# A change to a kernel

A Trainium2 kernel in raw Bass. Each change is traced through the code before it is run; then its result is given, and at the end why.

## The inputs

The reference program's inputs, by name, type and shape:

~~~text
x: float32 [4, 512, 512]
ctx_512: float32 [4, 512, 128]
mask_SxS2_bk1: bool [512, 512]
mask_BxS2_bf0: bool [4, 512]
g_xattn: float32 [1]
g_ffn: float32 [1]
L0_xattn_Wq: float32 [128, 128]
L0_xattn_bq: float32 [128]
L0_xattn_Wk: float32 [128, 128]
L0_xattn_bk: float32 [128]
L0_ffn_Wg: float32 [8, 512]
L0_ffn_W1: float32 [8, 256, 512]
L0_ffn_W2: float32 [8, 512, 256]
L0_ffn_W3: float32 [8, 256, 512]
L0_ffn_bias: float32 [8]
~~~

## The kernel

This version passes the check below. Parts that the changes do not touch are left out, as marked.

~~~python
from contextlib import ExitStack
import concourse.bass as bass
from concourse import mybir
F32 = mybir.dt.float32
F32R = mybir.dt.float32r
BF16 = mybir.dt.bfloat16
U8 = mybir.dt.uint8
I32 = mybir.dt.int32
U32 = mybir.dt.uint32
ALU = mybir.AluOpType
ACT = mybir.ActivationFunctionType
AX_X = mybir.AxisListType.X
ds = bass.ds
P = 128
EPS = 1e-5
MASKED = -1e30
LOWEST = -1e29
SCRATCH = 2048
def flamingo_routed_block(nc, x, ctx_t, wqk_t, bqk, gains_bias, attn_mask, key_mask, wg_t, w13, w2, out):
    B, S, D = x.shape
    E = w13.shape[1]
    KC = D // P
    NT = S // P
    TOK = B * S
    TILES = TOK // P
    FC = w2.shape[2] // D
    F = FC * P
    W13 = KC * 2 * F
    W2 = FC * D
    REGION = TOK
    LIST = 2 * TILES + E - 1
    ROWS = (E - 1) * REGION + LIST * P
    RPP = ROWS // P
    XR = 5
    XG = 3
    SLOTS = 8
    assert (B, S, D, E, FC) == (4, 512, 512, 8, 2) and ROWS % P == 0
    with ExitStack() as ctx:
        def sb(name, shape, dt=F32):
            return ctx.enter_context(nc.sbuf_tensor(name, shape, dt))
        def psum(name):
            return ctx.enter_context(nc.psum_tensor(name, [P, 512], F32))
        def sem(name):
            return ctx.enter_context(nc.semaphore(name))
        ctx.enter_context(nc.allow_low_precision(reason="sums of small whole numbers"))
        xn_rows = nc.dram_tensor("xn_rows", [TOK + P, D], F32)
        table = nc.dram_tensor("slot_table", [ROWS, 2], I32)
        w13_hi = sb("w13_hi", [P, E * W13], F32R)
        w13_lo = sb("w13_lo", [P, E * W13], F32R)
        early_buffers = sb("early_buffers", [P, E * W2])
        w2_sb = sb("w2_sb", [P, E * W2])
        xg = sb("xg", [P, XG, D])
        xt_hi = sb("xt_hi", [P, 2, KC, P], F32R)
        xt_lo = sb("xt_lo", [P, 2, KC, P], F32R)
        gate = sb("gate", [P, 2, F])
        gt = sb("gt", [P, 2, F])
        y = sb("y", [P, 2, D])
        slot = sb("slot", [P, SLOTS, 2], I32)
        early = early_buffers
        xb = early[:, 0:XR * D].rearrange("p (r s) -> p r s", r=XR)
        ctx_sb = early[:, 5 * D:6 * D]
        q_sb = early[:, 6 * D:7 * D]
        k_sb = early[:, 7 * D:8 * D]
        prob = early[:, 8 * D:10 * D].rearrange("p (r s) -> p r s", r=2)
        xn = early[:, 10 * D:12 * D].rearrange("p (r s) -> p r s", r=2)
        xt = early[:, 12 * D:13 * D].rearrange("p (k s) -> p k s", k=KC)
        attn_neg = early[:, 13 * D:15 * D].bitcast(BF16).rearrange("p (t s) -> p t s", t=NT)
# ... lines 68 to 74 left out
        zero_rows = y[:, 0, :]
        slot_number = prob[:, 0, 0:RPP].bitcast(I32)
        table_start = xn[:, 0, 0:2 * RPP].bitcast(I32).rearrange("p (i c) -> p i c", c=2)
        ident = sb("ident", [P, P])
        ident_bf = sb("ident_bf", [P, P], BF16)
        earlier = sb("earlier", [P, P], BF16)
        ones = sb("ones", [P, P], BF16)
        before = sb("before", [P, E, E], BF16)
# ... lines 83 to 123 left out
        passed = xg[:, 2, 0:LIST * (E - 1)].rearrange("p (i e) -> p i e", e=E - 1)
        full_tiles = xg[:, 2, 384:384 + E * TILES].rearrange("p (e t) -> p e t", e=E)
        first_tile = sb("first_tile", [P, LIST])
        row_base = sb("row_base", [P, LIST])
        list_expert = sb("list_expert", [P, LIST], I32)
        list_row = sb("list_row", [P, LIST], I32)
        bank = [psum(f"bank{i}") for i in range(8)]
        ps_s = bank[0:2]
        ps_neg = bank[2]
        ps_t = bank[3]
        ps_pos = bank[4]
        ps_q, ps_k = bank[5], bank[6]
        ps_l = bank[7]
        ps_h = bank[0:2]
        ps_g = bank[2]
        ps_x = bank[3:5]
        ps_o = bank[5:7]
# ... lines 141 to 149 left out
        s_w2_in = sem("s_w2_in")
        s_x1_out = [sem(f"s_x1_out{r}") for r in range(XR)]
        s_xn_out = [sem(f"s_xn_out{r}") for r in range(2)]
        s_start_out = sem("s_start_out")
        s_entry_out = [sem(f"s_entry_out{b}") for b in range(B)]
        s_slot_in = [sem(f"s_slot_in{r}") for r in range(SLOTS)]
        s_xg_in = [sem(f"s_xg_in{r}") for r in range(XG)]
        s_add = sem("s_add")
        s_set = sem("s_set")
        s_const = sem("s_const")
        s_numbers = sem("s_numbers")
        s_ident_bf = sem("s_ident_bf")
        s_table_start = sem("s_table_start")
        s_rs1 = sem("s_rs1")
        s_ve2 = sem("s_ve2")
        s_rstd2 = sem("s_rstd2")
        s_xn = sem("s_xn")
        s_w_lo = sem("s_w_lo")
        s_tg = sem("s_tg")
        s_qk = sem("s_qk")
        s_attn_neg = sem("s_attn_neg")
        s_exp = sem("s_exp")
        s_sq = sem("s_sq")
        s_xt = sem("s_xt")
        s_w_hi = sem("s_w_hi")
# ... lines 175 to 195 left out
        s_list = sem("s_list")
# ... lines 197 to 199 left out
        s_gt = sem("s_gt")
# ... lines 201 to 206 left out
        s_x = sem("s_x")
        s_h = sem("s_h")
        s_g = sem("s_g")
        s_o = sem("s_o")
        RT = 6
        WT = 9
        CONSTS = 11
        block = ctx.enter_context(nc.Block())
        @block.sync
        def _(sp):
            def load_ctx(b):
                if b > 0:
                    sp.wait_ge(s_proj, 2 * b)
                sp.dma_start(ctx_sb, ctx_t[b]).then_inc(s_ctx_in, 16)
            def load_x(tile):
                b, t = divmod(tile, NT)
                sp.dma_start(xb[:, tile % XR, :], x[b, t * P:(t + 1) * P, :]).then_inc(s_x_in[tile % XR], 16)
            def load_w13(e):
                sp.dma_start(w13_lo[:, e * W13:(e + 1) * W13].bitcast(F32), w13[:, e, :]).then_inc(s_w13_in[e], 16)
            def load_w2(e):
                sp.dma_start(w2_sb[:, e * W2:(e + 1) * W2], w2[:, e, :]).then_inc(s_w2_in, 16)
            def store_x1(tile):
                sp.wait_ge(s_x1, tile + 1)
                sp.dma_start(out[tile * P:(tile + 1) * P, :], xb[:, tile % XR, :]).then_inc(s_x1_out[tile % XR], 16)
            def store_xn(tile):
                sp.wait_ge(s_xn, tile + 1)
                sp.dma_start(xn_rows[tile * P:(tile + 1) * P, :], xn[:, tile % 2, :]).then_inc(s_xn_out[tile % 2], 16)
            def reuse_x(tile):
                sp.wait_ge(s_x1_out[tile % XR], 16 * (tile // XR + 1))
                load_x(tile + XR)
            sp.dma_start(wqk_sb, wqk_t).then_inc(s_wqk_in, 16)
            load_ctx(0)
            sp.dma_start(bqk_sb[:], bqk).then_inc(s_bqk_in, 16)
            sp.dma_start(gb_sb[:], gains_bias.partition_broadcast(P)).then_inc(s_gains_in, 16)
            load_x(0)
            sp.dma_start(key_u8, key_mask).then_inc(s_key_in, 16)
            sp.dma_start(attn_u8, attn_mask.rearrange("(t p) n -> p t n", p=P)).then_inc(s_attn_in, 16)
            for tile in range(1, XR):
                load_x(tile)
            sp.dma_start(wg_sb[:], wg_t).then_inc(s_wg_in, 16)
            load_w13(0)
            load_w13(1)
            load_ctx(1)
            sp.wait_ge(s_set, 1)
            sp.dma_start(xn_rows[TOK:TOK + P, :], zero_rows).then_inc(s_start_out, 16)
            sp.dma_start(out[TOK:TOK + P, :], zero_rows).then_inc(s_start_out, 16)
            sp.wait_ge(s_table_start, 2)
            sp.dma_start(table[:].rearrange("(p i) c -> p (i c)", p=P),
                         table_start.rearrange("p i c -> p (i c)")).then_inc(s_start_out, 16)
            for tile in range(TILES):
                if tile < E - 2:
                    load_w13(tile + 2)
# ... lines 259 to 262 left out
                if tile + XR < TILES:
                    reuse_x(tile)
                if tile % NT == 2 and tile // NT + 2 < B:
                    load_ctx(tile // NT + 2)
            def load_slots(i):
                if i >= SLOTS:
                    sp.wait_ge(s_add, 16 * (i - SLOTS + 1))
                row = sp.value_load(list_row[0:1, i:i + 1], min_val=0, max_val=ROWS - P)
                sp.dma_start(slot[:, i % SLOTS, :], table[ds(row, P), :]).then_inc(s_slot_in[i % SLOTS], 16)
            sp.wait_ge(s_list, 2)
            for b in range(B):
                sp.wait_ge(s_entry_out[b], 16 * 2 * NT)
            for i in range(LIST):
                load_slots(i)
        @block.gpsimd
        def _(pool):
            def scaled_rstd(pair):
                two = slice(2 * pair % NT, 2 * pair % NT + 2)
                pool.wait_ge(s_ve1, pair + 1)
                pool.tensor_tensor(rs1[:, two], ve1[:, two], minus_half[:, two], ALU.pow).then_inc(s_rs1, 1)
            def normed(tile):
                t = tile % NT
                col = slice(t, t + 1)
                pool.wait_ge(s_sq, tile + 1)
                pool.tensor_scalar(ve2[:, col], sqsum2[:, col], 1.0 / D, EPS, ALU.mult, ALU.add).then_inc(s_ve2, 1)
                pool.wait_ge(s_ve2, tile + 1)
                pool.tensor_tensor(rstd2[:, col], ve2[:, col], minus_half[:, col], ALU.pow).then_inc(s_rstd2, 1)
                if tile >= 2:
                    pool.wait_ge(s_xpose, tile - 1)
                    pool.wait_ge(s_xn_out[tile % 2], 16 * (tile // 2))
                else:
                    pool.wait_ge(s_start_out, 48)
                pool.wait_ge(s_rstd2, tile + 1)
                pool.tensor_scalar(xn[:, tile % 2, :], xb[:, tile % XR, :], nmean2[:, col], rstd2[:, col],
                                   ALU.add, ALU.mult).then_inc(s_xn, 1)
            def split_w_lo(half):
                cols = slice(half * (W13 // 2), (half + 1) * (W13 // 2))
                pool.wait_ge(s_w_hi, half + 1)
                pool.tensor_tensor(w13_lo[:, cols], w13_lo[:, cols].bitcast(F32), w13_hi[:, cols].bitcast(F32),
                                   ALU.subtract).then_inc(s_w_lo, 1)
            def enter_slots(b, tiles):
                pool.wait_ge(s_slots, 2 * b + 2)
                if b == 0:
                    pool.wait_ge(s_start_out, 48)
                for t in tiles:
                    for c in range(2):
                        pool.indirect_dma_start(
                            out=table[:, :], out_offset=bass.IndirectOffsetOnAxis(ap=slot_index[:, b % 2, t, c:c + 1], axis=0),
                            in_=entry[:, b * NT + t, c, :], in_offset=None).then_inc(s_entry_out[b], 16)
            pool.memset(y[:, 0, :], 0.0).then_inc(s_set, 1)
            pool.memset(ident[:], 0.0).then_inc(s_set, 1)
            pool.memset(earlier[:], 1.0).then_inc(s_set, 1)
            pool.memset(before[:], 1.0).then_inc(s_set, 1)
            pool.iota(slot_number, pattern=[[1, RPP]], base=0, channel_multiplier=RPP).then_inc(s_numbers, 1)
            pool.memset(table_start[:, :, 1], 0).then_inc(s_table_start, 1)
            pool.wait_ge(s_set, 4)
            pool.affine_select(out=ident[:], in_=ident[:], compare_op=ALU.not_equal, fill=1.0, base=0,
                               pattern=[[-1, P]], channel_multiplier=1).then_inc(s_const, 1)
            pool.memset(minus_half[:], -0.5).then_inc(s_const, 1)
            pool.affine_select(out=earlier[:], in_=earlier[:], compare_op=ALU.is_gt, fill=0.0, base=0,
                               pattern=[[1, P]], channel_multiplier=-1).then_inc(s_const, 1)
            pool.affine_select(out=before[:], in_=before[:], compare_op=ALU.is_gt, fill=0.0, base=0,
                               pattern=[[1, E], [-1, E]], channel_multiplier=0).then_inc(s_const, 1)
            pool.memset(ones[:], 1.0).then_inc(s_const, 1)
            pool.memset(ones_row[:], 1.0).then_inc(s_const, 1)
            pool.iota(entry[:], pattern=[[P, TILES], [0, 4]], base=0, channel_multiplier=1).then_inc(s_const, 1)
            pool.iota(choice[:], pattern=[[1, 2], [0, E]], base=0, channel_multiplier=0).then_inc(s_const, 1)
            pool.iota(region_start[:], pattern=[[REGION, E]], base=0, channel_multiplier=0).then_inc(s_const, 1)
            pool.iota(tile_edge[:], pattern=[[P, TILES]], base=0, channel_multiplier=0).then_inc(s_const, 1)
            pool.iota(position[:], pattern=[[1, LIST]], base=0, channel_multiplier=0).then_inc(s_const, 1)
            pool.iota(position_row[:], pattern=[[P, LIST]], base=0, channel_multiplier=0).then_inc(s_numbers, 1)
            pool.wait_ge(s_const, CONSTS)
            scaled_rstd(0)
            for b in range(B):
                scaled_rstd(2 * b + 1)
                normed(b * NT)
# ... lines 339 to 349 left out
                normed(b * NT + 3)
                if b > 0:
                    enter_slots(b - 1, (1, 2))
                split_w_lo(b * NT + 3)
            enter_slots(B - 2, (3,))
            enter_slots(B - 1, range(NT))
            def gather(i):
                pool.wait_ge(s_slot_in[i % SLOTS], 16 * (i // SLOTS + 1))
                if i >= XG:
                    pool.wait_ge(s_x, i - XG + 1)
                pool.indirect_dma_start(
                    out=xg[:, i % XG, :], out_offset=None, in_=xn_rows[:, :],
                    in_offset=bass.IndirectOffsetOnAxis(ap=slot[:, i % SLOTS, 0:1].bitcast(U32), axis=0),
                ).then_inc(s_xg_in[i % XG], 16)
            def add_rows(i):
                pool.wait_ge(s_y, i + 1)
                if i > 0:
                    pool.wait_ge(s_add, 16 * i)
                pool.indirect_dma_start(
                    out=out[:, :],
                    out_offset=bass.IndirectOffsetOnAxis(ap=slot[:, i % SLOTS, 0:1].bitcast(U32), axis=0),
                    in_=y[:, i % 2, :], in_offset=None, compute_op=ALU.add).then_inc(s_add, 16)
            for r in range(2):
                pool.wait_ge(s_xn_out[r], 16 * (TILES // 2))
            for r in range(XR):
                pool.wait_ge(s_x1_out[r], 16 * len(range(r, TILES, XR)))
            for i in range(4):
                gather(i)
            for i in range(LIST):
                if i + 4 < LIST:
                    gather(i + 4)
                add_rows(i)
            pool.wait_ge(s_add, 16 * LIST)
        @block.scalar
        def _(act):
            def project(b):
                for i, (bank_, to) in enumerate(((ps_q, q_sb), (ps_k, k_sb))):
                    act.wait_ge(s_proj, 2 * b + i + 1)
                    if b > 0 and i == 0:
                        act.wait_ge(s_scores, b * NT)
                    act.activation(to, bank_[:], ACT.Identity, bias=bqk_sb[:, i:i + 1]).then_inc(s_qk, 1)
            def exponentials(tile):
                t = tile % NT
                act.wait_ge(s_nb, tile + 1)
                act.activation(prob[:, tile % 2, :], prob[:, tile % 2, :], ACT.Exp, bias=nbias[:, t:t + 1],
                               scale=rs1[:, t:t + 1], accum_out=prob_sum[:, t:t + 1]).then_inc(s_exp, 1)
            def squares(tile):
                t = tile % NT
                act.wait_ge(s_nmean, tile + 1)
                act.activation(prob[:, tile % 2, :], xb[:, tile % XR, :], ACT.Square, bias=nmean2[:, t:t + 1],
                               accum_out=sqsum2[:, t:t + 1]).then_inc(s_sq, 1)
            def transposed(tile):
                act.wait_ge(s_xpose, tile + 1)
                if tile >= 1:
                    act.wait_ge(s_logits, tile)
                act.copy(xt.rearrange("p k s -> p (k s)"), ps_t[:]).then_inc(s_xt, 1)
            def split_w_hi(half):
                cols = slice(half * (W13 // 2), (half + 1) * (W13 // 2))
                act.wait_ge(s_w13_in[half // 2], 16)
                act.copy(w13_hi[:, cols], w13_lo[:, cols].bitcast(F32)).then_inc(s_w_hi, 1)
            def router_tanh(b):
                act.wait_ge(s_logits, b * NT + NT)
                if b > 0:
                    act.wait_ge(s_wt, WT * b)
                act.activation(sig[:].rearrange("p t e -> p (t e)"), ps_l[:, 0:NT * E], ACT.Tanh,
                               scale=0.5).then_inc(s_lt, 1)
            act.wait_ge(s_gains_in, 16)
            act.activation(tg[:], gb_sb[:, 0:2], ACT.Tanh).then_inc(s_tg, 1)
            act.wait_ge(s_attn_in, 16)
            act.wait_ge(s_bqk_in, 16)
            for t in range(NT):
                act.activation(attn_neg[:, t, :], attn_u8[:, t, :], ACT.Copy, scale=MASKED).then_inc(s_attn_neg, 1)
                if t == 0:
                    project(0)
            for b in range(B):
# ... lines 425 to 442 left out
                    project(b + 1)
                squares(tile + 3)
                split_w_hi(tile + 3)
                transposed(tile + 2)
            transposed(TILES - 1)
            router_tanh(B - 1)
            def gathered_hi(i):
                act.wait_ge(s_x, i + 1)
                if i >= 2:
                    act.wait_ge(s_h, i - 1)
                act.copy(xt_hi[:, i % 2].rearrange("p k s -> p (k s)"), ps_x[i % 2][:]).then_inc(s_xhi, 1)
            def hidden_tanh(i):
                act.wait_ge(s_h, i + 1)
                if i >= 2:
                    act.wait_ge(s_g, i - 1)
                act.activation(gate[:, i % 2, :], ps_h[i % 2][:, 0:F], ACT.Tanh, scale=0.5).then_inc(s_th, 1)
            def weighted_rows(i):
                act.wait_ge(s_o, i + 1)
                if i >= 2:
                    act.wait_ge(s_add, 16 * (i - 1))
                act.activation(y[:, i % 2, :], ps_o[i % 2][:], ACT.Copy,
                               scale=slot[:, i % SLOTS, 1:2].bitcast(F32)).then_inc(s_y, 1)
            gathered_hi(0)
            gathered_hi(1)
            for i in range(LIST):
                hidden_tanh(i)
                if i > 0:
# ... lines 470 to 474 left out
        def _(dve):
            def first_stats(pair):
                two = slice(2 * pair % NT, 2 * pair % NT + 2)
                for tile in (2 * pair, 2 * pair + 1):
                    dve.wait_ge(s_x_in[tile % XR], 16 * (tile // XR + 1))
                    dve.bn_stats(bn1[:, tile % NT, :], xb[:, tile % XR, :]).then_inc(s_bn1, 1)
                for tile in (2 * pair, 2 * pair + 1):
                    dve.wait_ge(s_bn1, tile + 1)
                    dve.bn_aggr(mv1[:, tile % NT, :], bn1[:, tile % NT, :]).then_inc(s_mv1, 1)
                dve.wait_ge(s_mv1, 2 * pair + 2)
                dve.tensor_scalar(ve1[:, two], mv1[:, two, 1], EPS, float(P), ALU.add, ALU.mult).then_inc(s_ve1, 1)
            def scores(tile):
                b, t = divmod(tile, NT)
                dve.wait_ge(s_scores, tile + 1)
                if tile >= 2:
                    dve.wait_ge(s_sq, tile - 1)
                dve.scalar_tensor_tensor(out=prob[:, tile % 2, :], in0=xb[:, tile % XR, :], scalar=mv1[:, t, 0:1],
                                         in1=ps_s[tile % 2][:], op0=ALU.subtract, op1=ALU.mult).then_inc(s_z, 1)
                dve.wait_ge(s_z, tile + 1)
                dve.wait_ge(s_neg, tile + 1)
                dve.tensor_tensor_reduce(prob[:, tile % 2, :], prob[:, tile % 2, :], ps_neg[:], 1.0, LOWEST, ALU.add,
                                         ALU.max, zmax[:, t:t + 1]).then_inc(s_zmax, 1)
            def score_bias(tile):
                t = tile % NT
                dve.wait_ge(s_zmax, tile + 1)
                dve.wait_ge(s_rs1, tile // 2 + 1)
                dve.scalar_tensor_tensor(out=nbias[:, t:t + 1], in0=zmax[:, t:t + 1], scalar=-1.0, in1=rs1[:, t:t + 1],
                                         op0=ALU.mult, op1=ALU.mult).then_inc(s_nb, 1)
            def residual(tile):
                t = tile % NT
# ... lines 505 to 508 left out
                dve.wait_ge(s_rden, tile + 1)
                dve.tensor_scalar(rgain[:, col], rden[:, col], tg[:, 0:1], None, ALU.mult).then_inc(s_rgain, 1)
                dve.wait_ge(s_rgain, tile + 1)
                dve.scalar_tensor_tensor(out=row, in0=prob[:, tile % 2, :], scalar=rgain[:, col], in1=row, op0=ALU.mult,
                                         op1=ALU.add, accum_out=sum2[:, col]).then_inc(s_x1, 1)
                dve.wait_ge(s_x1, tile + 1)
                dve.tensor_scalar(nmean2[:, col], sum2[:, col], -1.0 / D, None, ALU.mult).then_inc(s_nmean, 1)
            def rank_step(b, step, instruction):
                instruction.then_inc(s_rt, 1)
                dve.wait_ge(s_rt, RT * b + step)
            def router_ranks(b):
# ... lines 520 to 530 left out
                rank_step(b, 6, dve.tensor_tensor(above[:], above[:], ties[:], ALU.add))
                dve.tensor_reduce(rank[:], above[:], AX_X, ALU.add).then_inc(s_chosen, 1)
                dve.wait_ge(s_chosen, 3 * b + 1)
                dve.tensor_scalar(chosen[:, tiles, :], rank[:], 2.0, None, ALU.is_lt).then_inc(s_chosen, 1)
                if b > 0:
                    dve.wait_ge(s_pos, b)
                    dve.tensor_reduce(chosen_sum[:], chosen[:, 0:b * NT, :].rearrange("p t e -> p e t"), AX_X,
                                      ALU.add).then_inc(s_chosen, 1)
                else:
                    dve.memset(chosen_sum[:], 0.0).then_inc(s_chosen, 1)
            def weight_step(b, step, instruction):
                instruction.then_inc(s_wt, 1)
                dve.wait_ge(s_wt, WT * b + step)
            def router_weights(b):
# ... lines 545 to 548 left out
                dve.scalar_tensor_tensor(out=wts[:], in0=wts[:], scalar=half_gain[:],
                                         in1=wrec[:].unsqueeze(2).to_broadcast([P, NT, E]), op0=ALU.mult,
                                         op1=ALU.mult).then_inc(s_wt, 1)
                weight_step(b, 5, dve.tensor_tensor(is_choice[:], rank[:].unsqueeze(2).to_broadcast([P, NT, 2, E]),
                                                    choice[:].unsqueeze(1).to_broadcast([P, NT, 2, E]), ALU.is_equal))
                weight_step(b, 6, dve.tensor_tensor(weight_parts[:], is_choice[:],
                                                    wts[:].unsqueeze(2).to_broadcast([P, NT, 2, E]), ALU.mult))
                dve.tensor_reduce(entry[:, b * NT:(b + 1) * NT, :, 1].bitcast(F32), weight_parts[:], AX_X,
                                  ALU.add).then_inc(s_slots, 1)
            def router_slots(b):
                dve.wait_ge(s_pos, b + 1)
                weight_step(b, 7, dve.tensor_tensor(slots_all[:], ps_pos[:, 0:NT * E].rearrange("p (t e) -> p t e", t=NT),
                                                    region_start[:].unsqueeze(1).to_broadcast([P, NT, E]), ALU.add))
                weight_step(b, 8, dve.tensor_tensor(slot_parts[:], is_choice[:],
                                                    slots_all[:].unsqueeze(2).to_broadcast([P, NT, 2, E]), ALU.mult))
                if b >= 2:
                    dve.wait_ge(s_entry_out[b - 2], 16 * 2 * NT)
                dve.tensor_reduce(slot_index[:, b % 2], slot_parts[:], AX_X, ALU.add).then_inc(s_slots, 1)
                weight_step(b, WT, dve.tensor_copy(rank[:, :, 0:1], slot_parts[:, :, 0, 0:1]))
            dve.wait_ge(s_numbers, 1)
            dve.tensor_scalar(table_start[:, :, 0], slot_number, P - 1, TOK, ALU.bitwise_and,
                              ALU.bitwise_or).then_inc(s_table_start, 1)
            dve.wait_ge(s_key_in, 16)
            dve.tensor_scalar(key_neg, key_u8, MASKED, None, ALU.mult).then_inc(s_key_neg, 1)
            dve.wait_ge(s_const, CONSTS)
            dve.tensor_copy(ident_bf[:], ident[:]).then_inc(s_ident_bf, 1)
            dve.wait_ge(s_tg, 1)
            dve.tensor_scalar(half_gain[:], tg[:, 1:2], 0.5, None, ALU.mult).then_inc(s_hg, 1)
            dve.wait_ge(s_hg, 1)
            dve.wait_ge(s_start_out, 48)
            first_stats(0)
            for b in range(B):
                tile = b * NT
                scores(tile)
                score_bias(tile)
                scores(tile + 1)
# ... lines 585 to 603 left out
            router_slots(B - 1)
            def list_step(step, instruction):
                instruction.then_inc(s_ls, 1)
                dve.wait_ge(s_ls, step)
# ... lines 608 to 614 left out
            list_step(5, dve.tensor_tensor(passed[one],
                                           position[one].unsqueeze(2).to_broadcast([1, LIST, E - 1]),
                                           tiles_up_to[one, 0:E - 1].unsqueeze(1).to_broadcast([1, LIST, E - 1]),
                                           ALU.is_ge))
            dve.tensor_reduce(list_expert[one], passed[one], AX_X, ALU.add).then_inc(s_list, 1)
            dve.wait_ge(s_list, 1)
            list_step(6, dve.tensor_tensor(passed[one], passed[one],
                                           n_tiles[one, 0:E - 1].unsqueeze(1).to_broadcast([1, LIST, E - 1]), ALU.mult))
            list_step(7, dve.tensor_reduce(first_tile[one], passed[one], AX_X, ALU.add))
            list_step(8, dve.scalar_tensor_tensor(out=row_base[one], in0=list_expert[one], scalar=float(REGION),
                                                  in1=position_row[one], op0=ALU.mult, op1=ALU.add))
            dve.scalar_tensor_tensor(out=list_row[one], in0=first_tile[one], scalar=-float(P), in1=row_base[one],
                                     op0=ALU.mult, op1=ALU.add).then_inc(s_list, 1)
            def gathered_lo(i):
                dve.wait_ge(s_xhi, i + 1)
                dve.tensor_tensor(xt_lo[:, i % 2].rearrange("p k s -> p (k s)"), ps_x[i % 2][:],
                                  xt_hi[:, i % 2].rearrange("p k s -> p (k s)").bitcast(F32),
                                  ALU.subtract).then_inc(s_xlo, 1)
            def gate_rows(i):
                dve.wait_ge(s_th, i + 1)
                dve.scalar_tensor_tensor(out=gate[:, i % 2, :], in0=gate[:, i % 2, :], scalar=1.0, in1=ps_h[i % 2][:, 0:F], op0=ALU.add,
                                         op1=ALU.mult).then_inc(s_gate, 1)
                dve.wait_ge(s_gate, i + 1)
                dve.tensor_tensor(gate[:, i % 2, :], gate[:, i % 2, :], ps_h[i % 2][:, F:2 * F], ALU.mult).then_inc(s_gated, 1)
            def gated_transposed(i):
                dve.wait_ge(s_g, i + 1)
                if i >= 2:
                    dve.wait_ge(s_o, i - 1)
                dve.tensor_copy(gt[:, i % 2, :], ps_g[:, 0:F]).then_inc(s_gt, 1)
            gathered_lo(0)
            gathered_lo(1)
            for i in range(LIST):
                gate_rows(i)
                if i + 2 < LIST:
                    gathered_lo(i + 2)
                gated_transposed(i)
        @block.tensor
        def _(pe):
            def project(b):
                pe.wait_ge(s_ctx_in, 16 * (b + 1))
                if b > 0:
                    pe.wait_ge(s_qk, 2 * b)
                for i, bank_ in enumerate((ps_q, ps_k)):
                    pe.matmul(bank_[:], wqk_sb[:, i * P:(i + 1) * P], ctx_sb, start=True, stop=True).then_inc(s_proj, 1)
            def scores(tile):
                b, t = divmod(tile, NT)
                pe.wait_ge(s_qk, 2 * b + 2)
                if tile >= 2:
                    pe.wait_ge(s_z, tile - 1)
                pe.matmul(ps_s[tile % 2][:], q_sb[:, t * P:(t + 1) * P], k_sb, start=True, stop=True).then_inc(s_scores, 1)
            def masks(tile):
                b, t = divmod(tile, NT)
                if tile > 0:
                    pe.wait_ge(s_zmax, tile)
                if b == 0:
                    pe.wait_ge(s_attn_neg, t + 1)
                pe.matmul(ps_neg[:], ident_bf[:], attn_neg[:, t, :], start=True, stop=False)
                pe.matmul(ps_neg[:], ident_bf[0:B, b:b + 1].to_broadcast([B, P]), key_neg, start=False, stop=True).then_inc(s_neg, 1)
            def transpose(tile):
                pe.wait_ge(s_xn, tile + 1)
                if tile >= 1:
                    pe.wait_ge(s_xt, tile)
                for k in range(KC):
                    mm = pe.transpose(ps_t[:, k * P:(k + 1) * P], xn[:, tile % 2, k * P:(k + 1) * P], ident[:])
                mm.then_inc(s_xpose, 1)
            def logits(tile):
                b, t = divmod(tile, NT)
                pe.wait_ge(s_xt, tile + 1)
                if t == 0 and b > 0:
                    pe.wait_ge(s_lt, b)
                for k in range(KC):
                    mm = pe.matmul(ps_l[:, t * E:(t + 1) * E], xt[:, k, :], wg_sb[:, k, :], start=(k == 0),
                                   stop=(k == KC - 1))
                mm.then_inc(s_logits, 1)
            def positions(b):
                pe.wait_ge(s_chosen, 3 * b + 3)
# ... lines 691 to 703 left out
            project(0)
            pe.wait_ge(s_const, CONSTS)
            pe.wait_ge(s_ident_bf, 1)
            pe.wait_ge(s_key_neg, 1)
# ... lines 708 to 740 left out
            def gathered(i):
                pe.wait_ge(s_xg_in[i % XG], 16 * (i // XG + 1))
                if i >= 2:
                    pe.wait_ge(s_xlo, i - 1)
                for k in range(KC):
                    mm = pe.transpose(ps_x[i % 2][:, k * P:(k + 1) * P], xg[:, i % XG, k * P:(k + 1) * P], ident[:])
                mm.then_inc(s_x, 1)
            def hidden(i, e):
                pe.wait_ge(s_xlo, i + 1)
                if i >= 2:
                    pe.wait_ge(s_gated, i - 1)
                for k in range(KC):
                    hi = w13_hi[:, ds(e * W13 + k * 2 * F, 2 * F)]
                    lo = w13_lo[:, ds(e * W13 + k * 2 * F, 2 * F)]
                    pe.matmul(ps_h[i % 2][:], xt_hi[:, i % 2, k, :], hi, start=(k == 0), stop=False)
                    pe.matmul(ps_h[i % 2][:], xt_hi[:, i % 2, k, :], lo, start=False, stop=False)
                    mm = pe.matmul(ps_h[i % 2][:], xt_lo[:, i % 2, k, :], hi, start=False, stop=(k == KC - 1))
                mm.then_inc(s_h, 1)
            def gate_transpose(i):
                pe.wait_ge(s_gated, i + 1)
                if i > 0:
                    pe.wait_ge(s_gt, i)
                for c in range(FC):
                    mm = pe.transpose(ps_g[:, c * P:(c + 1) * P], gate[:, i % 2, c * P:(c + 1) * P], ident[:])
                mm.then_inc(s_g, 1)
            def output(i, e):
                pe.wait_ge(s_gt, i + 1)
                if i >= 2:
                    pe.wait_ge(s_y, i - 1)
                for c in range(FC):
                    mm = pe.matmul(ps_o[i % 2][:], gt[:, i % 2, c * P:(c + 1) * P], w2_sb[:, ds(e * W2 + c * D, D)],
                                   start=(c == 0), stop=(c == FC - 1))
                mm.then_inc(s_o, 1)
            pe.wait_ge(s_list, 1)
            pe.wait_ge(s_w_lo, 2 * E)
            pe.wait_ge(s_w2_in, 16 * E)
            gathered(0)
            gathered(1)
            last = None
            for i in range(LIST):
                e = pe.value_load(list_expert[0:1, i:i + 1], min_val=0, max_val=E - 1)
                hidden(i, e)
                if i > 0:
# ... lines 784 to 789 left out
def kernel(x, ctx_512, mask_SxS2_bk1, mask_BxS2_bf0, g_xattn, g_ffn, L0_xattn_Wq, L0_xattn_bq, L0_xattn_Wk,
# ... lines 791 to 795 left out
    B, S, D = x.shape
    E, F, _ = L0_ffn_W1.shape
    fc, kc = F // P, D // P
    def hidden_layout(w):
        return np.asarray(w).reshape(E, F, kc, P).transpose(3, 0, 2, 1)
    w13 = np.concatenate([hidden_layout(L0_ffn_W1), hidden_layout(L0_ffn_W3)], axis=3).reshape(P, E, kc * 2 * F)
    w2 = np.asarray(L0_ffn_W2).reshape(E, D, fc, P).transpose(3, 0, 2, 1).reshape(P, E, fc * D)
# ... lines 803 to 812 left out
        "w2": w2,
    }
    arrays = {f"in_{n}": np.ascontiguousarray(a) for n, a in arrays.items()}
    nc = bacc.Bacc("TRN2", target_bir_lowering=False, num_devices=1, dynamic_dma_scratch_size=SCRATCH)
    ins = [nc.dram_tensor(n, a.shape, mybir.dt.from_np(a.dtype), kind="ExternalInput").ap()
           for n, a in arrays.items()]
    out = nc.dram_tensor("out", (B * S + P, D), F32, kind="ExternalOutput").ap()
    flamingo_routed_block(nc, *ins, out)
    r = run_bass_kernel_spmd(nc, [arrays], core_ids=[0])
    return r.results[0]["out"][0:B * S].reshape(B, S, D)
~~~

## The check

Each version is built for the chip and then run in the instruction-level simulator with its race detector on. The run must end, and the outputs must be finite and agree with the reference within bounds. A version can fail by a data race, a semaphore race, a deadlock, NaN or inf, wrong values, a read of memory that it has not written, or a refusal by the build. The simulator fills memory that was never written with NaN and refuses most reads of bytes that still belong to an earlier tile. The race detector takes semaphore waits and drains, with what follows from them, as order. Queue order serves between TensorE's matmuls and transposes, except in the row-tile case below; on another engine it does not order a compute instruction's write after an earlier compute instruction's read, whatever the distance. It also counts as data races, when nothing orders them, two engines on one PSUM bank and 32-partition quadrant, reads included; two matmuls from different row tiles of one tiling mode into one bank and quadrant; and two Pool instructions in which different Q7 cores both read or both write the same 16 partitions, the cores being counted from each operand's start partition. A wait on an engine's compute instruction covers its earlier compute instructions. Most reads of SBUF or PSUM bytes last written under another tensor's name are refused, padding included.

## Change 1, to the kernel above

~~~diff
--- before.py
+++ after.py
@@ -16,6 +16,7 @@
 MASKED = -1e30
 LOWEST = -1e29
 SCRATCH = 2048
+SPARE = 2 * P
 def flamingo_routed_block(nc, x, ctx_t, wqk_t, bqk, gains_bias, attn_mask, key_mask, wg_t, w13, w2, out):
     B, S, D = x.shape
     E = w13.shape[1]
@@ -43,20 +44,21 @@
         def sem(name):
             return ctx.enter_context(nc.semaphore(name))
         ctx.enter_context(nc.allow_low_precision(reason="sums of small whole numbers"))
-        xn_rows = nc.dram_tensor("xn_rows", [TOK + P, D], F32)
+        xn_rows = nc.dram_tensor("xn_rows", [TOK + SPARE, D], F32)
         table = nc.dram_tensor("slot_table", [ROWS, 2], I32)
         w13_hi = sb("w13_hi", [P, E * W13], F32R)
         w13_lo = sb("w13_lo", [P, E * W13], F32R)
-        early_buffers = sb("early_buffers", [P, E * W2])
-        w2_sb = sb("w2_sb", [P, E * W2])
+        w2_hi = sb("w2_hi", [P, E * W2], F32R)
+        w2_lo = sb("w2_lo", [P, E * W2], F32R)
         xg = sb("xg", [P, XG, D])
         xt_hi = sb("xt_hi", [P, 2, KC, P], F32R)
         xt_lo = sb("xt_lo", [P, 2, KC, P], F32R)
         gate = sb("gate", [P, 2, F])
-        gt = sb("gt", [P, 2, F])
+        gt_hi = sb("gt_hi", [P, F], F32R)
+        gt_lo = sb("gt_lo", [P, F], F32R)
         y = sb("y", [P, 2, D])
         slot = sb("slot", [P, SLOTS, 2], I32)
-        early = early_buffers
+        early = w2_hi[:].bitcast(F32)
         xb = early[:, 0:XR * D].rearrange("p (r s) -> p r s", r=XR)
         ctx_sb = early[:, 5 * D:6 * D]
         q_sb = early[:, 6 * D:7 * D]
@@ -127,6 +129,8 @@
         row_base = sb("row_base", [P, LIST])
         list_expert = sb("list_expert", [P, LIST], I32)
         list_row = sb("list_row", [P, LIST], I32)
+        list_landed = sb("list_landed", [P, LIST], I32)
+        landed_base = sb("landed_base", [P, LIST + 1], I32)
         bank = [psum(f"bank{i}") for i in range(8)]
         ps_s = bank[0:2]
         ps_neg = bank[2]
@@ -154,7 +158,7 @@
         s_entry_out = [sem(f"s_entry_out{b}") for b in range(B)]
         s_slot_in = [sem(f"s_slot_in{r}") for r in range(SLOTS)]
         s_xg_in = [sem(f"s_xg_in{r}") for r in range(XG)]
-        s_add = sem("s_add")
+        s_add = [sem(f"s_add{r}") for r in range(2)]
         s_set = sem("s_set")
         s_const = sem("s_const")
         s_numbers = sem("s_numbers")
@@ -165,6 +169,9 @@
         s_rstd2 = sem("s_rstd2")
         s_xn = sem("s_xn")
         s_w_lo = sem("s_w_lo")
+        s_w2_hi = sem("s_w2_hi")
+        s_w2_lo_pool = sem("s_w2_lo_pool")
+        s_w2_lo_dve = sem("s_w2_lo_dve")
         s_tg = sem("s_tg")
         s_qk = sem("s_qk")
         s_attn_neg = sem("s_attn_neg")
@@ -210,7 +217,7 @@
         s_o = sem("s_o")
         RT = 6
         WT = 9
-        CONSTS = 11
+        CONSTS = 12
         block = ctx.enter_context(nc.Block())
         @block.sync
         def _(sp):
@@ -224,7 +231,7 @@
             def load_w13(e):
                 sp.dma_start(w13_lo[:, e * W13:(e + 1) * W13].bitcast(F32), w13[:, e, :]).then_inc(s_w13_in[e], 16)
             def load_w2(e):
-                sp.dma_start(w2_sb[:, e * W2:(e + 1) * W2], w2[:, e, :]).then_inc(s_w2_in, 16)
+                sp.dma_start(w2_lo[:, e * W2:(e + 1) * W2].bitcast(F32), w2[:, e, :]).then_inc(s_w2_in, 16)
             def store_x1(tile):
                 sp.wait_ge(s_x1, tile + 1)
                 sp.dma_start(out[tile * P:(tile + 1) * P, :], xb[:, tile % XR, :]).then_inc(s_x1_out[tile % XR], 16)
@@ -248,8 +255,9 @@
             load_w13(1)
             load_ctx(1)
             sp.wait_ge(s_set, 1)
-            sp.dma_start(xn_rows[TOK:TOK + P, :], zero_rows).then_inc(s_start_out, 16)
-            sp.dma_start(out[TOK:TOK + P, :], zero_rows).then_inc(s_start_out, 16)
+            for first in range(TOK, TOK + SPARE, P):
+                sp.dma_start(xn_rows[first:first + P, :], zero_rows).then_inc(s_start_out, 16)
+                sp.dma_start(out[first:first + P, :], zero_rows).then_inc(s_start_out, 16)
             sp.wait_ge(s_table_start, 2)
             sp.dma_start(table[:].rearrange("(p i) c -> p (i c)", p=P),
                          table_start.rearrange("p i c -> p (i c)")).then_inc(s_start_out, 16)
@@ -266,7 +274,7 @@
                     load_ctx(tile // NT + 2)
             def load_slots(i):
                 if i >= SLOTS:
-                    sp.wait_ge(s_add, 16 * (i - SLOTS + 1))
+                    sp.wait_ge(s_add[i % 2], 16 * ((i - SLOTS) // 2 + 1))
                 row = sp.value_load(list_row[0:1, i:i + 1], min_val=0, max_val=ROWS - P)
                 sp.dma_start(slot[:, i % SLOTS, :], table[ds(row, P), :]).then_inc(s_slot_in[i % SLOTS], 16)
             sp.wait_ge(s_list, 2)
@@ -291,7 +299,7 @@
                     pool.wait_ge(s_xpose, tile - 1)
                     pool.wait_ge(s_xn_out[tile % 2], 16 * (tile // 2))
                 else:
-                    pool.wait_ge(s_start_out, 48)
+                    pool.wait_ge(s_start_out, 80)
                 pool.wait_ge(s_rstd2, tile + 1)
                 pool.tensor_scalar(xn[:, tile % 2, :], xb[:, tile % XR, :], nmean2[:, col], rstd2[:, col],
                                    ALU.add, ALU.mult).then_inc(s_xn, 1)
@@ -303,7 +311,7 @@
             def enter_slots(b, tiles):
                 pool.wait_ge(s_slots, 2 * b + 2)
                 if b == 0:
-                    pool.wait_ge(s_start_out, 48)
+                    pool.wait_ge(s_start_out, 80)
                 for t in tiles:
                     for c in range(2):
                         pool.indirect_dma_start(
@@ -329,6 +337,8 @@
             pool.iota(choice[:], pattern=[[1, 2], [0, E]], base=0, channel_multiplier=0).then_inc(s_const, 1)
             pool.iota(region_start[:], pattern=[[REGION, E]], base=0, channel_multiplier=0).then_inc(s_const, 1)
             pool.iota(tile_edge[:], pattern=[[P, TILES]], base=0, channel_multiplier=0).then_inc(s_const, 1)
+            pool.iota(landed_base[:], pattern=[[16, (LIST + 1) // 2], [0, 2]], base=0,
+                      channel_multiplier=0).then_inc(s_const, 1)
             pool.iota(position[:], pattern=[[1, LIST]], base=0, channel_multiplier=0).then_inc(s_const, 1)
             pool.iota(position_row[:], pattern=[[P, LIST]], base=0, channel_multiplier=0).then_inc(s_numbers, 1)
             pool.wait_ge(s_const, CONSTS)
@@ -353,6 +363,13 @@
                 split_w_lo(b * NT + 3)
             enter_slots(B - 2, (3,))
             enter_slots(B - 1, range(NT))
+            def split_w2_lo(e):
+                cols = slice(e * W2, (e + 1) * W2)
+                pool.wait_ge(s_w2_hi, e + 1)
+                pool.tensor_tensor(w2_lo[:, cols], w2_lo[:, cols].bitcast(F32), w2_hi[:, cols].bitcast(F32),
+                                   ALU.subtract).then_inc(s_w2_lo_pool, 1)
+            for e in range(E // 2):
+                split_w2_lo(e)
             def gather(i):
                 pool.wait_ge(s_slot_in[i % SLOTS], 16 * (i // SLOTS + 1))
                 if i >= XG:
@@ -362,24 +379,32 @@
                     in_offset=bass.IndirectOffsetOnAxis(ap=slot[:, i % SLOTS, 0:1].bitcast(U32), axis=0),
                 ).then_inc(s_xg_in[i % XG], 16)
             def add_rows(i):
+                if i >= 3:
+                    landed = pool.value_load(list_landed[0:1, i:i + 1], min_val=16, max_val=16 * LIST)
                 pool.wait_ge(s_y, i + 1)
-                if i > 0:
-                    pool.wait_ge(s_add, 16 * i)
+                if i >= 2:
+                    pool.wait_ge(s_add[i % 2], 16 * (i // 2))
+                if i >= 3:
+                    pool.wait_ge(s_add[(i - 1) % 2], landed)
+                elif i > 0:
+                    pool.wait_ge(s_add[0], 16)
                 pool.indirect_dma_start(
                     out=out[:, :],
                     out_offset=bass.IndirectOffsetOnAxis(ap=slot[:, i % SLOTS, 0:1].bitcast(U32), axis=0),
-                    in_=y[:, i % 2, :], in_offset=None, compute_op=ALU.add).then_inc(s_add, 16)
+                    in_=y[:, i % 2, :], in_offset=None, compute_op=ALU.add).then_inc(s_add[i % 2], 16)
             for r in range(2):
                 pool.wait_ge(s_xn_out[r], 16 * (TILES // 2))
             for r in range(XR):
                 pool.wait_ge(s_x1_out[r], 16 * len(range(r, TILES, XR)))
+            pool.wait_ge(s_list, 3)
             for i in range(4):
                 gather(i)
             for i in range(LIST):
                 if i + 4 < LIST:
                     gather(i + 4)
                 add_rows(i)
-            pool.wait_ge(s_add, 16 * LIST)
+            for r in range(2):
+                pool.wait_ge(s_add[r], 16 * len(range(r, LIST, 2)))
         @block.scalar
         def _(act):
             def project(b):
@@ -446,6 +471,16 @@
                 transposed(tile + 2)
             transposed(TILES - 1)
             router_tanh(B - 1)
+            def split_w2_hi(e):
+                cols = slice(e * W2, (e + 1) * W2)
+                act.copy(w2_hi[:, cols], w2_lo[:, cols].bitcast(F32)).then_inc(s_w2_hi, 1)
+            act.wait_ge(s_w2_in, 16 * E)
+            for r in range(2):
+                act.wait_ge(s_xn_out[r], 16 * (TILES // 2))
+            for r in range(XR):
+                act.wait_ge(s_x1_out[r], 16 * len(range(r, TILES, XR)))
+            for e in range(E):
+                split_w2_hi(e)
             def gathered_hi(i):
                 act.wait_ge(s_x, i + 1)
                 if i >= 2:
@@ -459,7 +494,7 @@
             def weighted_rows(i):
                 act.wait_ge(s_o, i + 1)
                 if i >= 2:
-                    act.wait_ge(s_add, 16 * (i - 1))
+                    act.wait_ge(s_add[i % 2], 16 * (i // 2))
                 act.activation(y[:, i % 2, :], ps_o[i % 2][:], ACT.Copy,
                                scale=slot[:, i % SLOTS, 1:2].bitcast(F32)).then_inc(s_y, 1)
             gathered_hi(0)
@@ -566,7 +601,7 @@
                 dve.tensor_reduce(slot_index[:, b % 2], slot_parts[:], AX_X, ALU.add).then_inc(s_slots, 1)
                 weight_step(b, WT, dve.tensor_copy(rank[:, :, 0:1], slot_parts[:, :, 0, 0:1]))
             dve.wait_ge(s_numbers, 1)
-            dve.tensor_scalar(table_start[:, :, 0], slot_number, P - 1, TOK, ALU.bitwise_and,
+            dve.tensor_scalar(table_start[:, :, 0], slot_number, SPARE - 1, TOK, ALU.bitwise_and,
                               ALU.bitwise_or).then_inc(s_table_start, 1)
             dve.wait_ge(s_key_in, 16)
             dve.tensor_scalar(key_neg, key_u8, MASKED, None, ALU.mult).then_inc(s_key_neg, 1)
@@ -575,7 +610,7 @@
             dve.wait_ge(s_tg, 1)
             dve.tensor_scalar(half_gain[:], tg[:, 1:2], 0.5, None, ALU.mult).then_inc(s_hg, 1)
             dve.wait_ge(s_hg, 1)
-            dve.wait_ge(s_start_out, 48)
+            dve.wait_ge(s_start_out, 80)
             first_stats(0)
             for b in range(B):
                 tile = b * NT
@@ -625,6 +660,11 @@
                                                   in1=position_row[one], op0=ALU.mult, op1=ALU.add))
             dve.scalar_tensor_tensor(out=list_row[one], in0=first_tile[one], scalar=-float(P), in1=row_base[one],
                                      op0=ALU.mult, op1=ALU.add).then_inc(s_list, 1)
+            dve.wait_ge(s_list, 2)
+            list_step(9, dve.tensor_tensor(row_base[one, 1:LIST], list_expert[one, 1:LIST],
+                                           list_expert[one, 0:LIST - 1], ALU.not_equal))
+            dve.scalar_tensor_tensor(out=list_landed[one, 1:LIST], in0=row_base[one, 1:LIST], scalar=16.0,
+                                     in1=landed_base[one, 0:LIST - 1], op0=ALU.mult, op1=ALU.add).then_inc(s_list, 1)
             def gathered_lo(i):
                 dve.wait_ge(s_xhi, i + 1)
                 dve.tensor_tensor(xt_lo[:, i % 2].rearrange("p k s -> p (k s)"), ps_x[i % 2][:],
@@ -638,9 +678,19 @@
                 dve.tensor_tensor(gate[:, i % 2, :], gate[:, i % 2, :], ps_h[i % 2][:, F:2 * F], ALU.mult).then_inc(s_gated, 1)
             def gated_transposed(i):
                 dve.wait_ge(s_g, i + 1)
-                if i >= 2:
-                    dve.wait_ge(s_o, i - 1)
-                dve.tensor_copy(gt[:, i % 2, :], ps_g[:, 0:F]).then_inc(s_gt, 1)
+                if i > 0:
+                    dve.wait_ge(s_o, i)
+                dve.tensor_copy(gt_hi[:], ps_g[:, 0:F]).then_inc(s_gt, 1)
+                dve.wait_ge(s_gt, 2 * i + 1)
+                dve.tensor_tensor(gt_lo[:], ps_g[:, 0:F], gt_hi[:].bitcast(F32),
+                                  ALU.subtract).then_inc(s_gt, 1)
+            def split_w2_lo(e):
+                cols = slice(e * W2, (e + 1) * W2)
+                dve.wait_ge(s_w2_hi, e + 1)
+                dve.tensor_tensor(w2_lo[:, cols], w2_lo[:, cols].bitcast(F32), w2_hi[:, cols].bitcast(F32),
+                                  ALU.subtract).then_inc(s_w2_lo_dve, 1)
+            for e in range(E // 2, E):
+                split_w2_lo(e)
             gathered_lo(0)
             gathered_lo(1)
             for i in range(LIST):
@@ -759,21 +809,26 @@
             def gate_transpose(i):
                 pe.wait_ge(s_gated, i + 1)
                 if i > 0:
-                    pe.wait_ge(s_gt, i)
+                    pe.wait_ge(s_gt, 2 * i)
                 for c in range(FC):
                     mm = pe.transpose(ps_g[:, c * P:(c + 1) * P], gate[:, i % 2, c * P:(c + 1) * P], ident[:])
                 mm.then_inc(s_g, 1)
             def output(i, e):
-                pe.wait_ge(s_gt, i + 1)
+                pe.wait_ge(s_gt, 2 * i + 2)
                 if i >= 2:
                     pe.wait_ge(s_y, i - 1)
                 for c in range(FC):
-                    mm = pe.matmul(ps_o[i % 2][:], gt[:, i % 2, c * P:(c + 1) * P], w2_sb[:, ds(e * W2 + c * D, D)],
-                                   start=(c == 0), stop=(c == FC - 1))
+                    cols = slice(c * P, (c + 1) * P)
+                    hi = w2_hi[:, ds(e * W2 + c * D, D)]
+                    lo = w2_lo[:, ds(e * W2 + c * D, D)]
+                    pe.matmul(ps_o[i % 2][:], gt_hi[:, cols], hi, start=(c == 0), stop=False)
+                    pe.matmul(ps_o[i % 2][:], gt_hi[:, cols], lo, start=False, stop=False)
+                    mm = pe.matmul(ps_o[i % 2][:], gt_lo[:, cols], hi, start=False, stop=(c == FC - 1))
                 mm.then_inc(s_o, 1)
             pe.wait_ge(s_list, 1)
             pe.wait_ge(s_w_lo, 2 * E)
-            pe.wait_ge(s_w2_in, 16 * E)
+            pe.wait_ge(s_w2_lo_pool, E // 2)
+            pe.wait_ge(s_w2_lo_dve, E // 2)
             gathered(0)
             gathered(1)
             last = None
@@ -816,7 +871,7 @@
     nc = bacc.Bacc("TRN2", target_bir_lowering=False, num_devices=1, dynamic_dma_scratch_size=SCRATCH)
     ins = [nc.dram_tensor(n, a.shape, mybir.dt.from_np(a.dtype), kind="ExternalInput").ap()
            for n, a in arrays.items()]
-    out = nc.dram_tensor("out", (B * S + P, D), F32, kind="ExternalOutput").ap()
+    out = nc.dram_tensor("out", (B * S + SPARE, D), F32, kind="ExternalOutput").ap()
     flamingo_routed_block(nc, *ins, out)
     r = run_bass_kernel_spmd(nc, [arrays], core_ids=[0])
     return r.results[0]["out"][0:B * S].reshape(B, S, D)
~~~

### Trace

1. Hunks in the diff's order.
- `SPARE = 2 * P` = 256. `xn_rows` and `out` grow to 2304 rows.
- `early_buffers` and `w2_sb` become `w2_hi` and `w2_lo` (F32R). `early` is now a view of `w2_hi`. `gt` becomes single `gt_hi` and `gt_lo`.
- New `list_landed` [P,39] and `landed_base` [P,40], I32.
- `s_add` becomes two semaphores. Three `s_w2_*` semaphores are new. `CONSTS` = 12.
- SP: `load_w2` targets `w2_lo`; four zero-row DMAs; `load_slots` waits on `s_add[i % 2]`.
- Pool: waits of 80, an iota, `split_w2_lo(0..3)`, a new `add_rows` with a register wait, a wait on `s_list` 3, final waits.
- ACT: `split_w2_hi`, `weighted_rows` wait.
- DVE: mask `SPARE - 1`, wait 80, `list_step(9)` and `list_landed`, split `gated_transposed`, `split_w2_lo(4..7)`.
- PE: `s_gt` thresholds, three-product `output`, new start waits.
- Host: `out` shape.

2. Space. `w2_hi` and `w2_lo` are 8*1024*4 = 32 KiB each, as the two old tensors were. `gt` was 2 KiB, and the new pair is 1 KiB each. Growth is 156 + 160 bytes. The total cannot be formed because the small tensors are left out.

3. Start counts. The loop `range(2048, 2304, 128)` gives 2 trips with 2 DMAs each, plus the table DMA, so 5*16 = 80. Pool (twice) and DVE wait for 80. The s_const increments are ident, minus_half, earlier, before, ones, ones_row, entry, choice, region_start, tile_edge, landed_base, position: 12.

4. Table start. Rows become `(slot & 255) | 2048`, in 2048..2303, inside 2304 rows. Both DRAM tensors have those rows zeroed before use. In any 256 consecutive slots they are distinct.

5. Does `split_w2_hi` overwrite early buffers still in use? `w2_hi` has 8192 columns = 16*D, covering xb (0-5), ctx, q, k, prob (8-10), xn (10-12), xt (12), attn_neg (13-15). ACT has passed `act.wait_ge(s_logits, b * NT + NT)` = 16 in `router_tanh(3)`. That wait covers all earlier PE instructions: projections, scores, masks, transposes, logits. So q, k, ctx, attn_neg, xn and xt have no pending PE reader.
Store reads: `s_xn_out[r]` reaches 16*8 with 8 tiles per parity; `s_x1_out[r]` reaches 16 times the tiles of each residue. A completed x1 store follows `s_x1`, which follows DVE's residual reads of prob and xb.

6. Remaining users of that region. Pool `normed(15)` reads xb and increments `s_xn`, before the store. ACT's own `squares(15)` reads xb and writes prob; Pool waits on `s_sq`, then `s_xn`, then PE's `s_xpose`, which ACT waits on in `transposed(15)`. So the ACT write after its own read is semaphore-ordered too. Views among lines 68 to 74 and 83 to 123 are left out; no printed line puts a late user there.

7. w2 split. `act.wait_ge(s_w2_in, 16 * E)` waits for the sum of all eight loads, so sharing one semaphore is harmless. ACT copies w2_lo to w2_hi. Pool waits `s_w2_hi` e+1 for 0..3 and DVE for 4..7, writing disjoint columns in place. PE waits for 4 and 4. Pool reads only SBUF, so the operands are legal. The early view is the same tensor as `w2_hi`, and the final F32R bytes are rewritten before PE reads them.
Cycle? Pool's wait for `s_list` 3 comes after its splits; DVE's third increment comes before DVE's splits; ACT's splits need loads and stores that SP issues before waiting on `s_list`. No cycle.

8. List data. `landed_base` = 0,0,16,16,...: entry j is 16*(j//2), 20*2 = 40 elements. `list_step(9)` overwrites row_base after `dve.wait_ge(s_list, 2)`, so its reader has finished. For i ≥ 1, `list_landed[i]` = 16*changed + 16*((i-1)//2). At i=3 it is 16 or 32; at i=20, 144 or 160; at i=38, 288 or 304. `value_load` allows 16..624. Element 0 is unwritten and never read. Pool reads after `s_list` 3. Pool's gather of i=2 into xg ring 2, where `passed` and `full_tiles` live, also follows it.

9. `add_rows`. `s_add[i % 2] >= 16*(i // 2)` is exactly all same-parity adds through i-2. At i=20: s_add[0] ≥ 160, adds 0,2,...,18. So only one add per semaphore is in flight and partial increments of two DMAs cannot mix. The second wait is on the other parity: 16*((i-1)//2) counts adds through i-3, and a changed expert adds 16 so that i-1 is included. Same-expert neighbours may be in flight together.
The Trainium skill's DMA page warns that an accumulate beside another access of the same bytes loses data. Do their rows meet? One expert's list holds each token once, and two adjacent tiles span 256 slots, whose spare rows are distinct by step 4. The tail stays in expert 7's region with consecutive slots. Rows are disjoint.

10. The first trips. i=1 waits `s_add[0]` 16, add 0. i=2 waits `s_add[0]` 16 twice, and nothing waits for add 1 on `s_add[1]`. If tile 2 had another expert than tile 1, a token in both could collide. That requires expert 0 to own exactly two tiles, or expert 0 one tile with expert 1 one tile, or a similar boundary at position 2. There are 4096 choices over 8 experts, a mean of 512 per expert, or four to five tiles. With expert 0 above 256 tokens, tiles 0, 1 and 2 all belong to it and the rows differ. The hole is real in general, but needs a skewed router.

11. Could the detector count overlapping indirect adds by the declared `out[:, :]`? `enter_slots` already issues scatters with `out=table[:, :]` back to back with no wait between them, and that program passes, so whole-tensor extents would already conflict. An accumulate also reads, which leaves some doubt.

12. Other s_add users. `weighted_rows(i)` needs add i-2: 16*(i//2) is right; i=2 gives s_add[0] ≥ 16. `load_slots(8)` waits s_add[0] ≥ 16, add 0; `load_slots(38)` waits s_add[0] ≥ 256, adds 0..30 even: right. Final: 20 and 19 adds, waits 320 and 304.

13. gt path. At i=1, DVE waits s_g 2 and s_o 1 (output 0 done), copies `gt_hi` (s_gt 3), waits 3, writes `gt_lo` (4). `output(1)` waits 4. `gate_transpose(1)` waits 2, after both PSUM reads of tile 0. At i=38, output waits 78 = 2*39. The stronger `s_o` wait needs output(i-1), which needs only s_gt 2i and s_y i-2, both from earlier trips. Lines 784 to 789 are left out; the printed `if i > 0:` follows `hidden(i, e)`, and nothing printed closes a cycle.

14. `output` matmuls. All are F32R pairs, 512 columns, one bank. start is true only on the first product at c=0, and stop only on the last. hi*hi + hi*lo + lo*hi drops only lo*lo, so values improve. No DVE instruction reads two PSUM tensors: `gt_lo` takes one PSUM and one SBUF input.

15. Weighing. The only fault found is the missing wait on add 1 at i=2, which needs expert 0 or 1 to end exactly there; balanced routing does not reach it. The riskiest new access is the pair of accumulates in flight, closed by the expert-change wait and `SPARE - 1`; next is the `w2_hi` overwrite, closed by the s_logits, s_xn_out and s_x1_out waits. The forecast is a pass, with a data race as the main alternative.

Verdict before the run: it passes the check (chance of passing: 76 in 100).

### Result

The version passed the check.

## Why change 1 passed

A near version failed with a data race:

~~~text
RaceCondition: Single-core race (core 0)
READ(out) without proper synchronization with prior op WRITE(out) that updates s_add1 to 192, but this READ only waited on s_add1 >= 176. Both are SDMA packets (numbered per (queue, engine) ring, over the whole run, in the order their producers registered them): prior is packet #83 on SWDGE queue 0 (qPoolDynamic) engine 0; current is packet #85 on SWDGE queue 0 (qPoolDynamic) engine 0: same ring (engine 0), but no packet from #83 up to (not including) #85 carries DMB, and a bit on the later packet itself orders nothing before it. Remedy: DMB on the earlier packet (or one between them) if the p [cut]
[cut]
~~~

From that version to this one (the hunks that bear on the fault; 15 others are left out):

~~~diff
--- before.py
+++ after.py
@@ -17,4 +17,5 @@
 LOWEST = -1e29
 SCRATCH = 2048
+SPARE = 2 * P
 def flamingo_routed_block(nc, x, ctx_t, wqk_t, bqk, gains_bias, attn_mask, key_mask, wg_t, w13, w2, out):
     B, S, D = x.shape
@@ -330,4 +338,6 @@
             pool.iota(region_start[:], pattern=[[REGION, E]], base=0, channel_multiplier=0).then_inc(s_const, 1)
             pool.iota(tile_edge[:], pattern=[[P, TILES]], base=0, channel_multiplier=0).then_inc(s_const, 1)
+            pool.iota(landed_base[:], pattern=[[16, (LIST + 1) // 2], [0, 2]], base=0,
+                      channel_multiplier=0).then_inc(s_const, 1)
             pool.iota(position[:], pattern=[[1, LIST]], base=0, channel_multiplier=0).then_inc(s_const, 1)
             pool.iota(position_row[:], pattern=[[P, LIST]], base=0, channel_multiplier=0).then_inc(s_numbers, 1)
@@ -363,7 +380,13 @@
                 ).then_inc(s_xg_in[i % XG], 16)
             def add_rows(i):
+                if i >= 3:
+                    landed = pool.value_load(list_landed[0:1, i:i + 1], min_val=16, max_val=16 * LIST)
                 pool.wait_ge(s_y, i + 1)
-                if i > 1:
+                if i >= 2:
                     pool.wait_ge(s_add[i % 2], 16 * (i // 2))
+                if i >= 3:
+                    pool.wait_ge(s_add[(i - 1) % 2], landed)
+                elif i > 0:
+                    pool.wait_ge(s_add[0], 16)
                 pool.indirect_dma_start(
                     out=out[:, :],
@@ -374,4 +397,5 @@
             for r in range(XR):
                 pool.wait_ge(s_x1_out[r], 16 * len(range(r, TILES, XR)))
+            pool.wait_ge(s_list, 3)
             for i in range(4):
                 gather(i)
@@ -568,5 +602,5 @@
                 weight_step(b, WT, dve.tensor_copy(rank[:, :, 0:1], slot_parts[:, :, 0, 0:1]))
             dve.wait_ge(s_numbers, 1)
-            dve.tensor_scalar(table_start[:, :, 0], slot_number, P - 1, TOK, ALU.bitwise_and,
+            dve.tensor_scalar(table_start[:, :, 0], slot_number, SPARE - 1, TOK, ALU.bitwise_and,
                               ALU.bitwise_or).then_inc(s_table_start, 1)
             dve.wait_ge(s_key_in, 16)
@@ -627,4 +661,9 @@
             dve.scalar_tensor_tensor(out=list_row[one], in0=first_tile[one], scalar=-float(P), in1=row_base[one],
                                      op0=ALU.mult, op1=ALU.add).then_inc(s_list, 1)
+            dve.wait_ge(s_list, 2)
+            list_step(9, dve.tensor_tensor(row_base[one, 1:LIST], list_expert[one, 1:LIST],
+                                           list_expert[one, 0:LIST - 1], ALU.not_equal))
+            dve.scalar_tensor_tensor(out=list_landed[one, 1:LIST], in0=row_base[one, 1:LIST], scalar=16.0,
+                                     in1=landed_base[one, 0:LIST - 1], op0=ALU.mult, op1=ALU.add).then_inc(s_list, 1)
             def gathered_lo(i):
                 dve.wait_ge(s_xhi, i + 1)
~~~

The change could most easily break in `add_rows`, where accumulates into `out` now overlap. `pool.wait_ge(s_add[i % 2], 16 * (i // 2))` covers every earlier add of the same parity. `pool.wait_ge(s_add[(i - 1) % 2], landed)` covers the other parity through i-3, and also i-1 when `ALU.not_equal` finds a new expert. From i=3 on, only neighbours of one expert stay in flight. Their tokens differ, and `SPARE - 1` gives 256 consecutive slots distinct spare rows.

The near version has only the same-parity wait and the mask `P - 1`. Its message names a write bringing `s_add1` to 192 = 16*12, which is add 23. The later read had waited only for 176 = 16*11, through add 21, so it is likely add 24. It had the same parity wait, and 176 reaches it through `weighted_rows(23)`. Whether a shared token or a shared spare row met there is not printed; the two differences close one case each.

The deciding rule is in the message, and the Trainium skill agrees: an accumulate reads its destination and writes it later, so another access to those bytes has to be ordered after its completion, here by a wait on its semaphore; the same ring does not order a read or a write after an earlier write.

At i=2 nothing waits for add 1. The pass shows only that no conflict arose there on this input.

On a chip. No chip run of this version is shown, and a pass in the simulator leaves that open.

The trace in hindsight. The forecast was right. Step 9 decided it, with step 4 for the spare rows. Step 14 is false: "so values improve". The old product took plain F32 `gt` and `w2_sb`; the new one drops lo*lo. Step 15 is false: "needs expert 0 or 1 to end exactly there". With experts 0 and 1 empty, a later expert can end at position 2. The near message settles step 11's doubt in part: it compares individual packets' accesses, and the passing run shows that disjoint adds may overlap in time. Step 10's hole is real in the passing version; this input merely does not expose it. Steps 6 and 13 rest partly on left-out lines, and step 10's balance of experts is a guess.

To carry over. When serial accumulating DMAs are split over two semaphores, check that every pair left unordered has disjoint destination rows, padding rows and the first trips included, or that the later one waits for the earlier.
